# Merging the dt-rank and B/C projections of the mamba stage into one matmul group, with the dt operands moved to partitions 96 to 103

A Trainium2 kernel in raw Bass, reviewed for correctness before it was run.

## The reference

~~~python
import numpy as np
import jax
import jax.numpy as jnp
def _softmax(x, axis=-1):
    return jax.nn.softmax(x, axis=axis)
def _gelu(x):
    return jax.nn.gelu(x, approximate=True)
def _silu(x):
    return jax.nn.silu(x)
def _sigmoid(x):
    return jax.nn.sigmoid(x)
def _layernorm(x, axis=-1, eps=1e-05):
    m = jnp.mean(x, axis=axis, keepdims=True)
    v = jnp.var(x, axis=axis, keepdims=True)
    return (x - m) / jnp.sqrt(v + eps)
def _scatter_add(tgt, idx, src, axis=0):
    return tgt.at[idx].add(src)
def _segment_sum(src, seg, n):
    return jax.ops.segment_sum(src, seg, n)
kernel_name = 'mk_adj_resnorm_d4_adj_r2_83c81e'
def setup_inputs(seed: int=0):
    np.random.seed(seed)
    _w = jnp.asarray
    def _rec_inputs():
        import jax
        import jax.numpy as jnp
        _gk = jax.random.key(seed)
        x = -0.0005207 + 1.001 * jax.random.normal(jax.random.fold_in(_gk, 1), (4096, 128), jnp.float32)
        _a = jax.random.bernoulli(jax.random.fold_in(_gk, 2), 0.00390625, (4096, 4096))
        _a = jnp.logical_or(_a, jnp.swapaxes(_a, -1, -2))
        _af = _a.astype(jnp.float32)
        adj = _af
        return (x, adj)
    x, adj = _rec_inputs()
    def _L0_gnn_setup():
        import jax, jax.numpy as jnp
        import numpy as np
        N = 4096
        IN = 128
        OUT = 128
        EDGE_P = 0.004
        key = jax.random.key(seed)
        k1, k2, k3, k4 = jax.random.split(key, 4)
        node_feats = jax.random.normal(k1, (N, IN), dtype=jnp.float32)
        a = (jax.random.uniform(k2, (N, N)) < EDGE_P).astype(jnp.float32)
        adj_matrix = jnp.maximum(a, a.T)
        W = jax.random.normal(k3, (OUT, IN), dtype=jnp.float32) / np.float32(np.sqrt(IN))
        b = jax.random.normal(k4, (OUT,), dtype=jnp.float32) * 0.01
        return {'node_feats': node_feats, 'adj_matrix': adj_matrix, 'W': W, 'b': b}
    _L0_gnn_all = _L0_gnn_setup()
    _L0_gnn_in = {k: v for k, v in _L0_gnn_all.items() if k in ('W', 'b')}
    del _L0_gnn_all
    def _L1_gnn_setup():
        import jax, jax.numpy as jnp
        import numpy as np
        N = 4096
        D = 128
        DENSITY = 0.02
        key = jax.random.key(seed)
        k1, k2, k3, k4 = jax.random.split(key, 4)
        inputs = jax.random.normal(k1, (N, D), dtype=jnp.float32)
        vals = jax.random.uniform(k2, (N, N), dtype=jnp.float32, minval=0.1, maxval=1.0)
        mask = jax.random.uniform(k3, (N, N), dtype=jnp.float32) < DENSITY
        adj = jnp.where(mask, vals, 0.0)
        H_v = 0.1 * jax.random.normal(k4, (D, 1), dtype=jnp.float32)
        return {'inputs': inputs, 'adj': adj, 'H_v': H_v}
    _L1_gnn_all = _L1_gnn_setup()
    _L1_gnn_in = {k: v for k, v in _L1_gnn_all.items() if k in ('H_v',)}
    del _L1_gnn_all
    def _L2_gnn_setup():
        import jax, jax.numpy as jnp
        import numpy as np
        N = 4096
        D = 128
        CUTOFF = 1.0
        MU = 1.0
        SIGMA = 0.5
        def sensitivity(r, mu, sigma):
            return jnp.exp(-(1.0 / r - 1.0 / mu) ** 2 / (2.0 * sigma * sigma))
        key = jax.random.key(seed)
        k_z, k_d, k_w = jax.random.split(key, 3)
        z = jax.random.normal(k_z, (N, D), dtype=jnp.float32)
        dist_matrix = jax.random.uniform(k_d, (N, N), dtype=jnp.float32) * 2.0 + 0.05
        W = jax.random.normal(k_w, (D, D), dtype=jnp.float32)
        B = jnp.zeros((D,), dtype=jnp.float32)
        return {'z': z, 'dist_matrix': dist_matrix, 'W': W, 'B': B}
    _L2_gnn_all = _L2_gnn_setup()
    _L2_gnn_in = {k: v for k, v in _L2_gnn_all.items() if k in ('W', 'B')}
    del _L2_gnn_all
    def _L3_gnn_setup():
        import jax, jax.numpy as jnp
        import numpy as np
        from jax import lax
        D_MODEL = 128
        D_STATE = 16
        D_CONV = 4
        EXPAND = 2
        D_INNER = EXPAND * D_MODEL
        DT_RANK = (D_MODEL + 15) // 16
        N = 2048
        EPS = 1e-05
        def _mamba(h, w_in, conv_w, conv_b, w_xp, w_dt, b_dt, A_log, D_skip, w_out):
            L = h.shape[0]
            xz = h @ w_in
            xc, z = (xz[:, :D_INNER], xz[:, D_INNER:])
            xpad = jnp.pad(xc, ((D_CONV - 1, 0), (0, 0)))
            xconv = sum((xpad[k:k + L] * conv_w[:, k] for k in range(D_CONV))) + conv_b
            u = jax.nn.silu(xconv)
            dbc = u @ w_xp
            dt = jax.nn.softplus(dbc[:, :DT_RANK] @ w_dt + b_dt)
            B = dbc[:, DT_RANK:DT_RANK + D_STATE]
            C = dbc[:, DT_RANK + D_STATE:]
            A = -jnp.exp(A_log)
            dA = jnp.exp(dt[:, :, None] * A[None])
            dBu = dt[:, :, None] * B[:, None, :] * u[:, :, None]
            def step(hst, inp):
                dAt, dBut, Ct = inp
                hst = dAt * hst + dBut
                return (hst, hst @ Ct)
            _, ys = lax.scan(step, jnp.zeros((D_INNER, D_STATE), h.dtype), (dA, dBu, C))
            y = ys + u * D_skip
            y = y * jax.nn.silu(z)
            return y @ w_out
        key = jax.random.key(seed)
        ks = jax.random.split(key, 16)
        x = jax.random.normal(ks[0], (N, D_MODEL), dtype=jnp.float32)
        a = jax.random.uniform(ks[1], (N, N), dtype=jnp.float32)
        adj = a / a.sum(axis=1, keepdims=True)
        s = lambda fi, fo: 1.0 / np.sqrt(fi)
        gcn_w = jax.random.uniform(ks[2], (D_MODEL, D_MODEL), jnp.float32, -s(D_MODEL, 0), s(D_MODEL, 0))
        gcn_b = jnp.zeros((D_MODEL,), jnp.float32)
        ln_g = jnp.ones((D_MODEL,), jnp.float32)
        ln_b = jnp.zeros((D_MODEL,), jnp.float32)
        w_in = jax.random.normal(ks[3], (D_MODEL, 2 * D_INNER), jnp.float32) * s(D_MODEL, 0)
        conv_w = jax.random.normal(ks[4], (D_INNER, D_CONV), jnp.float32) * s(D_CONV, 0)
        conv_b = jnp.zeros((D_INNER,), jnp.float32)
        w_xp = jax.random.normal(ks[5], (D_INNER, DT_RANK + 2 * D_STATE), jnp.float32) * s(D_INNER, 0)
        w_dt = jax.random.normal(ks[6], (DT_RANK, D_INNER), jnp.float32) * s(DT_RANK, 0)
        b_dt = jnp.log(jnp.expm1(jnp.exp(jax.random.uniform(ks[7], (D_INNER,), jnp.float32, np.log(0.001), np.log(0.1)))))
        A_log = jnp.log(jnp.broadcast_to(jnp.arange(1, D_STATE + 1, dtype=jnp.float32), (D_INNER, D_STATE)))
        D_skip = jnp.ones((D_INNER,), jnp.float32)
        w_out = jax.random.normal(ks[8], (D_INNER, D_MODEL), jnp.float32) * s(D_INNER, 0)
        return dict(x=x, adj=adj, gcn_w=gcn_w, gcn_b=gcn_b, ln_g=ln_g, ln_b=ln_b, w_in=w_in, conv_w=conv_w, conv_b=conv_b, w_xp=w_xp, w_dt=w_dt, b_dt=b_dt, A_log=A_log, D_skip=D_skip, w_out=w_out)
    _L3_gnn_all = _L3_gnn_setup()
    _L3_gnn_in = {k: v for k, v in _L3_gnn_all.items() if k in ('gcn_w', 'gcn_b', 'ln_g', 'ln_b', 'w_in', 'conv_w', 'conv_b', 'w_xp', 'w_dt', 'b_dt', 'A_log', 'D_skip', 'w_out')}
    del _L3_gnn_all
    return {'x': x, 'adj': adj, 'L0_gnn_W': _L0_gnn_in['W'], 'L0_gnn_b': _L0_gnn_in['b'], 'L1_gnn_H_v': _L1_gnn_in['H_v'], 'L2_gnn_W': _L2_gnn_in['W'], 'L2_gnn_B': _L2_gnn_in['B'], 'L3_gnn_gcn_w': _L3_gnn_in['gcn_w'], 'L3_gnn_gcn_b': _L3_gnn_in['gcn_b'], 'L3_gnn_ln_g': _L3_gnn_in['ln_g'], 'L3_gnn_ln_b': _L3_gnn_in['ln_b'], 'L3_gnn_w_in': _L3_gnn_in['w_in'], 'L3_gnn_conv_w': _L3_gnn_in['conv_w'], 'L3_gnn_conv_b': _L3_gnn_in['conv_b'], 'L3_gnn_w_xp': _L3_gnn_in['w_xp'], 'L3_gnn_w_dt': _L3_gnn_in['w_dt'], 'L3_gnn_b_dt': _L3_gnn_in['b_dt'], 'L3_gnn_A_log': _L3_gnn_in['A_log'], 'L3_gnn_D_skip': _L3_gnn_in['D_skip'], 'L3_gnn_w_out': _L3_gnn_in['w_out']}
def reference(x, adj, L0_gnn_W, L0_gnn_b, L1_gnn_H_v, L2_gnn_W, L2_gnn_B, L3_gnn_gcn_w, L3_gnn_gcn_b, L3_gnn_ln_g, L3_gnn_ln_b, L3_gnn_w_in, L3_gnn_conv_w, L3_gnn_conv_b, L3_gnn_w_xp, L3_gnn_w_dt, L3_gnn_b_dt, L3_gnn_A_log, L3_gnn_D_skip, L3_gnn_w_out):
    import jax
    import jax.numpy as jnp
    def _L0_gnn_ref(node_feats, adj_matrix, W, b):
        import jax, jax.numpy as jnp
        import numpy as np
        N = 4096
        IN = 128
        OUT = 128
        EDGE_P = 0.004
        n = adj_matrix.shape[0]
        adj = adj_matrix + jnp.eye(n, dtype=adj_matrix.dtype)
        deg = jnp.sum(adj, axis=1)
        dinv = jnp.where(deg > 0, deg ** (-0.5), 0.0)
        adj_norm = dinv[:, None] * adj * dinv[None, :]
        x = node_feats @ W.T + b
        mean = jnp.mean(x, axis=0, keepdims=True)
        std = jnp.std(x, axis=0, ddof=1, keepdims=True)
        x = (x - mean) / (std + 1e-06)
        return adj_norm @ x
    def _L1_gnn_ref(inputs, adj, H_v):
        import jax, jax.numpy as jnp
        import numpy as np
        N = 4096
        D = 128
        DENSITY = 0.02
        scores = jnp.squeeze(inputs @ H_v, -1)
        mask = adj != 0.0
        logits = adj * scores[None, :]
        neg = jnp.asarray(jnp.finfo(logits.dtype).min, logits.dtype)
        logits = jnp.where(mask, logits, neg)
        m = jnp.max(logits, axis=1, keepdims=True)
        e = jnp.where(mask, jnp.exp(logits - m), 0.0)
        s = jnp.sum(e, axis=1, keepdims=True)
        weights = e / jnp.where(s > 0, s, 1.0)
        return weights @ inputs
    def _L2_gnn_ref(z, dist_matrix, W, B):
        import jax, jax.numpy as jnp
        import numpy as np
        N = 4096
        D = 128
        CUTOFF = 1.0
        MU = 1.0
        SIGMA = 0.5
        def sensitivity(r, mu, sigma):
            return jnp.exp(-(1.0 / r - 1.0 / mu) ** 2 / (2.0 * sigma * sigma))
        msg = z @ W + B
        sens = sensitivity(dist_matrix, MU, SIGMA)
        weights = jnp.where(dist_matrix < CUTOFF, sens, 0.0)
        return weights @ msg
    def _L3_gnn_ref(x, adj, gcn_w, gcn_b, ln_g, ln_b, w_in, conv_w, conv_b, w_xp, w_dt, b_dt, A_log, D_skip, w_out):
        import jax, jax.numpy as jnp
        import numpy as np
        from jax import lax
        D_MODEL = 128
        D_STATE = 16
        D_CONV = 4
        EXPAND = 2
        D_INNER = EXPAND * D_MODEL
        DT_RANK = (D_MODEL + 15) // 16
        N = 2048
        EPS = 1e-05
        def _mamba(h, w_in, conv_w, conv_b, w_xp, w_dt, b_dt, A_log, D_skip, w_out):
            L = h.shape[0]
            xz = h @ w_in
            xc, z = (xz[:, :D_INNER], xz[:, D_INNER:])
            xpad = jnp.pad(xc, ((D_CONV - 1, 0), (0, 0)))
            xconv = sum((xpad[k:k + L] * conv_w[:, k] for k in range(D_CONV))) + conv_b
            u = jax.nn.silu(xconv)
            dbc = u @ w_xp
            dt = jax.nn.softplus(dbc[:, :DT_RANK] @ w_dt + b_dt)
            B = dbc[:, DT_RANK:DT_RANK + D_STATE]
            C = dbc[:, DT_RANK + D_STATE:]
            A = -jnp.exp(A_log)
            dA = jnp.exp(dt[:, :, None] * A[None])
            dBu = dt[:, :, None] * B[:, None, :] * u[:, :, None]
            def step(hst, inp):
                dAt, dBut, Ct = inp
                hst = dAt * hst + dBut
                return (hst, hst @ Ct)
            _, ys = lax.scan(step, jnp.zeros((D_INNER, D_STATE), h.dtype), (dA, dBu, C))
            y = ys + u * D_skip
            y = y * jax.nn.silu(z)
            return y @ w_out
        h = jax.nn.relu(adj @ x @ gcn_w + gcn_b)
        mu = h.mean(-1, keepdims=True)
        var = h.var(-1, keepdims=True)
        h = (h - mu) * lax.rsqrt(var + EPS) * ln_g + ln_b
        return _mamba(h, w_in, conv_w, conv_b, w_xp, w_dt, b_dt, A_log, D_skip, w_out)
    x = _layernorm(x + _L0_gnn_ref(x, adj, L0_gnn_W, L0_gnn_b), axis=-1)
    x = _layernorm(x + _L1_gnn_ref(x, adj, L1_gnn_H_v), axis=-1)
    x = _layernorm(x + _L2_gnn_ref(x, adj, L2_gnn_W, L2_gnn_B), axis=-1)
    x = _layernorm(x + _L3_gnn_ref(x, adj, L3_gnn_gcn_w, L3_gnn_gcn_b, L3_gnn_ln_g, L3_gnn_ln_b, L3_gnn_w_in, L3_gnn_conv_w, L3_gnn_conv_b, L3_gnn_w_xp, L3_gnn_w_dt, L3_gnn_b_dt, L3_gnn_A_log, L3_gnn_D_skip, L3_gnn_w_out), axis=-1)
    return x
_drawn_inputs = setup_inputs
def setup_inputs(seed=0):
    import zlib
    import numpy as np
    out = dict(_drawn_inputs(seed))
    spreads = {'L2_gnn_B': (0.0, 0.1),
     'L3_gnn_gcn_b': (0.0, 0.34),
     'L3_gnn_ln_g': (1.0, 0.2),
     'L3_gnn_ln_b': (0.0, 0.1),
     'L3_gnn_conv_b': (0.0, 0.1),
     'L3_gnn_D_skip': (1.0, 0.2)}
    factors = {'L0_gnn_b': 8.0}
    for name, (base, spread) in spreads.items():
        noise = np.random.default_rng([zlib.crc32(name.encode()), seed]).standard_normal(out[name].shape)
        drawn = base * np.exp(spread * noise) if base else spread * noise
        out[name] = jnp.asarray(drawn.astype(out[name].dtype))
    for name, factor in factors.items():
        out[name] = (out[name] * factor).astype(out[name].dtype)
    return out
~~~

## The kernel before

This version passed the check below.

Parts that the change does not touch are left out, as marked.

~~~python
from contextlib import ExitStack
import concourse.bass as bass
from concourse import mybir
ALU = mybir.AluOpType
ACT = mybir.ActivationFunctionType
AX_X = mybir.AxisListType.X
F32 = mybir.dt.float32
BF16 = mybir.dt.bfloat16
FP8 = mybir.dt.float8e4
P = 128
N = 4096
D = 128
T = N // P
CH = 512
NC = N // CH
DI = 2 * D
NH = DI // P
S = 16
R = 8
K = 4
EPS = 1e-5
FMAX = 3.4028234663852886e38
ZW = 3 * D + 4
PW = 1024
NP = N // PW
NPIECES = T * NP
BLK = PW // P
S_RANGE = 60.0
AT_SLOTS = 4
# ... lines 30 to 44 left out
def build(nc, x, adj, W0, b0, Hv, W2, B2, gcn_w, gcn_b, ln_g, ln_b, w_in, conv_w, conv_b, w_xp,
          w_dt, b_dt, A_log, D_skip, w_out, out):
    with ExitStack() as ctx:
        def sb(name, shape, dt=F32):
            return ctx.enter_context(nc.sbuf_tensor(name, shape, dt))
        def sem(name):
            return ctx.enter_context(nc.semaphore(name))
        bank = [ctx.enter_context(nc.psum_tensor(f"bank{i}", [P, CH], F32)) for i in range(8)]
# ... lines 53 to 60 left out
        zs2 = z1f[:, 0:N]
        zs = zs2.rearrange("p (t d) -> p t d", d=D)
        lin = z2f[:, 0:N]
        slots = [z1f[:, i * PW:(i + 1) * PW] for i in range(6)] + [z2f[:, N + i * PW:N + (i + 1) * PW] for i in range(2)]
# ... lines 65 to 76 left out
        neg_half = sb("neg_half", [P, T])
        half = sb("half", [P, 1])
        deg = sb("deg", [P, T])
        dinv = sb("dinv", [P, T])
        den = sb("den", [P, T])
        st_a = sb("st_a", [P, T])
        st_b = sb("st_b", [P, T])
        bn = sb("bn", [P, NC, 6])
        mv = sb("mv", [P, 2])
        mvs = sb("mvs", [P, 4, 2])
        omv4 = sb("omv4", [P, 4, 2])
        mst = sb("mst", [P, 4, 4])
        ones_f = sb("ones_f", [1, P])
        cs = sb("cs", [P, 4])
        nmax = sb("nmax", [P, 2])
        den1 = sb("den1", [P, 4])
        miss = sb("miss", [P, NPIECES])
        srow = sb("srow", [P, T])
        srange = sb("srange", [P, 4])
        flag = sb("flag", [1, 2], mybir.dt.int32)
        gw = sb("gw", [P, P])
        gbbc = sb("gbbc", [P, P])
        lng = sb("lng", [P, 1])
        lnb = sb("lnb", [P, 1])
        win = sb("win", [P, 2 * DI])
        cw = sb("cw", [P, NH, K])
        cb = sb("cb", [P, NH])
        wxp = sb("wxp", [P, NH, R + 2 * S])
        wxp3 = sb("wxp3", [P, NH, 3, 2 * S])
        wdt = sb("wdt", [R, DI])
        bdt = sb("bdt", [P, NH])
        alog = sb("alog", [P, NH, S])
        Aneg = alog
        dsk = sb("dsk", [P, NH])
        wout = sb("wout", [P, NH, D])
        sel = sb("sel", [96, 2 * S], BF16)
        state = sb("state", [P, NH, S])
        a_row = [arena[:, i * N:(i + 1) * N] for i in range(2)]
        w_row = arena[:, 2 * N:3 * N]
        tmp_row = arena[:, 3 * N:4 * N]
        s_bc = arena[:, 4 * N:5 * N]
        xT = arena[:, 5 * N:6 * N]
        ys2 = arena[:, 6 * N:7 * N]
        ys = ys2.rearrange("p (t d) -> p t d", d=D)
        at_sb = arena[:, 7 * N:7 * N + AT_SLOTS * CH].rearrange("p (a w) -> p a w", w=CH)
        w2, b2bc = (arena[:, 7 * N + AT_SLOTS * CH + i * P:7 * N + AT_SLOTS * CH + (i + 1) * P] for i in (1, 2))
        ax_all = arena[:, 3 * N:4 * N]
        hv_rep = arena[:, 7 * N + AT_SLOTS * CH:7 * N + AT_SLOTS * CH + P]
        def bc(stat, n=T):
            return stat.unsqueeze(2).broadcast_to([P, n, D])
        s_in = sem("s_in")
        s_const = sem("s_const")
        s_fill = sem("s_fill")
        dve_seq = sem("dve_seq")
        fast_seq = sem("fast_seq")
        mam_seq = sem("mam_seq")
        w2_in = sem("w2_in")
        w_tp = sem("w_tp")
# ... lines 135 to 174 left out
        def general_sems(name):
            names = ("x_tp",
                     "x_ev",
                     "var_rdy",
                     "pow_rdy",
                     "xn_rdy",
                     "deg_used",
                     "tp_done",
                     "at_ready",
                     "mm_done",
                     "y_read",
                     "nmax_rdy", "exp_rdy", "rec_rdy", "sens_rdy",
                     "w_rdy",
                     "seq")
            g = {n: sem(f"{name}_{n}") for n in names}
            g["a_loaded"] = [sem(f"{name}_a_loaded{i}") for i in range(2)]
            return g, Count()
        class Count:
            dve = xtp = xev = var = loaded = xn = 0
        LOADS = [
            (xs[:, :, :], x.rearrange("(t p) d -> p t d", p=P)),
            (w0n[:, :], W0), (b0c[:, :], b0.rearrange("(p a) -> p a", a=1)), (hvc[:, :], Hv),
            (hv_bc[:, :], Hv.rearrange("p a -> (p a)").partition_broadcast(P)),
            (gw[:, :], gcn_w), (gbbc[:, :], gcn_b.partition_broadcast(P)),
            (lng[:, :], ln_g.rearrange("(p a) -> p a", a=1)), (lnb[:, :], ln_b.rearrange("(p a) -> p a", a=1)),
            (win[:, :], w_in),
            (cw[:, :, :], conv_w.rearrange("(h p) k -> p h k", p=P)),
            (cb[:, :], conv_b.rearrange("(h p) -> p h", p=P)),
            (wxp[:, :, :], w_xp.rearrange("(h p) k -> p h k", p=P)),
            (wdt[:, :], w_dt), (bdt[:, :], b_dt.rearrange("(h p) -> p h", p=P)),
            (alog[:, :, :], A_log.rearrange("(h p) k -> p h k", p=P)),
            (dsk[:, :], D_skip.rearrange("(h p) -> p h", p=P)),
            (wout[:, :, :], w_out.rearrange("(h p) k -> p h k", p=P)),
        ]
        ALL_IN = 16 * len(LOADS)
        adj_t = adj.rearrange("(t p) j -> t p j", p=P)
        def on_pool(p):
            return p % 3 == 1 and p < NPIECES - 4
        pool_pieces = [p for p in range(NPIECES) if on_pool(p)]
        dve_pieces = [p for p in range(NPIECES) if not on_pool(p)]
        with nc.Block() as block:
            @block.sync
            def _(sp):
                for dst, src in LOADS:
                    sp.dma_start(dst, src, allow_slow_non_contiguous=True).then_inc(s_in, 16)
                for p in range(NPIECES):
                    k = p % len(slots)
                    if p >= len(slots):
                        old = p - len(slots)
                        sp.wait_ge(q_rdy, old + 1)
                        if on_pool(old):
                            sp.wait_ge(dif_sum, pool_pieces.index(old) + 1)
                        else:
                            sp.wait_ge(counted, dve_pieces.index(old) + 1)
                    sp.dma_start(slots[k], adj_t[p // NP][:, (p % NP) * PW:(p % NP + 1) * PW])\
                        .then_inc(landed[k], 16)
            @block.gpsimd
            def _(pool):
# ... lines 233 to 294 left out
                pe.wait_ge(mis_col, 1)
                nc.tensor.matmul(bank[7][0:1, 0:1], cs[:, 3:4], half[:, :], start=True, stop=True).then_inc(mis_tot, 1)
            @block.scalar
            def _(act):
                for g in range(NC):
                    act.wait_ge(p_tp, g + 1)
                    nc.scalar.copy(x_scr[:, g * CH:(g + 1) * CH], bank[g % 2][:, :]).then_inc(p_ev, 1)
                for c in range(NC):
                    act.wait_ge(lin_ps, c + 1)
                    nc.scalar.activation(lin[:, c * CH:(c + 1) * CH], bank[2 + c % 2][:, :], ACT.Identity,
                                         bias=b0c[:, :]).then_inc(lin_sb, 1)
                act.wait_ge(s_in, ALL_IN)
                for p in range(NPIECES):
                    act.wait_ge(q_tp, p + 1)
                    nc.scalar.copy(big[:, p * PW:(p + 1) * PW], bank[p % 4][:, :].bitcast(BF16), saturate=False)\
                        .then_inc(at_rdy, 1)
                    if p >= 2 and on_pool(p - 2):
                        a = slots[(p - 2) % len(slots)]
                        act.wait_ge(dif_rdy, pool_pieces.index(p - 2) + 1)
                        act.wait_ge(miss0, 1)
                        nc.scalar.activation(a, a, ACT.Abs, accum_out=miss[:, p - 2:p - 1]).then_inc(dif_sum, 1)
            @block.vector
            def _(dve):
                seq = Chain(dve, dve_seq)
                dve.wait_ge(w_tp, 1)
                nc.vector.tensor_copy(w0T[:, :], bank[4][:, 0:P]).then_inc(w_ev, 1)
                dve.wait_ge(s_in, ALL_IN)
                for k in range(3):
                    nc.vector.tensor_copy(wxp3[:, :, k, :], wxp[:, :, R:R + 2 * S])
                def binary(p):
                    a, k = slots[p % len(slots)], p % len(slots)
                    dve.wait_ge(landed[k], 16 * (p // len(slots) + 1))
                    if p >= 2:
                        dve.wait_ge(q_tp, p - 1)
                        if on_pool(p - 2):
                            dve.wait_ge(dif_rdy, pool_pieces.index(p - 2) + 1)
                        else:
                            dve.wait_ge(counted, dve_pieces.index(p - 2) + 1)
                    nc.vector.tensor_scalar(q01[:, p % 2, :], a, 1.0, None, ALU.is_equal).then_inc(q_rdy, 1)
                def compare(p):
                    if not on_pool(p):
                        a = slots[p % len(slots)]
                        dve.wait_ge(q_rdy, p + 1)
                        nc.vector.scalar_tensor_tensor(out=a, in0=a, scalar=1.0, in1=q01[:, p % 2, :],
                                                       op0=ALU.mult, op1=ALU.not_equal,
                                                       accum_out=miss[:, p:p + 1]).then_inc(counted, 1)
                nc.vector.memset(miss[:, :], 0.0).then_inc(miss0, 1)
                dve.wait_ge(miss0, 1)
                binary(0)
                for p in range(NPIECES):
                    if p + 1 < NPIECES:
                        binary(p + 1)
                    compare(p)
                    if p == 20:
                        for c in range(NC):
                            dve.wait_ge(lin_sb, c + 1)
                            seq(nc.vector.bn_stats(bn[:, c, :], lin[:, c * CH:(c + 1) * CH]))
# ... lines 352 to 366 left out
        def v4(ap):
            return ap.rearrange("p (q d) -> p q d", d=D)
        fast_count = []
        def fast_layer0():
            with nc.Block() as block:
# ... lines 372 to 404 left out
                def _(act):
                    for g in range(NC):
                        for part in range(2):
                            act.wait_ge(f_res, 2 * g + 1 + part)
                            nc.scalar.copy(z1[:, 4 * g:4 * g + 4, part * D:(part + 1) * D],
                                           v4(tmp[g % 2][part])).then_inc(f_hi, 1)
                @block.vector
# ... lines 412 to 471 left out
        def fast_rest():
            with nc.Block() as block:
# ... lines 474 to 493 left out
                def _(act):
                    nc.scalar.activation(wt[:, :], srow[:, :], ACT.Exp, bias=srange[:, 0:1]).then_inc(f_w, 1)
                    for g in range(NC):
                        for part in range(2):
                            act.wait_ge(e_res, 2 * g + 1 + part)
                            nc.scalar.copy(z2[:, 4 * g:4 * g + 4, part * D:(part + 1) * D],
                                           v4(tmp[g % 2][part])).then_inc(e_hi, 1)
                @block.vector
# ... lines 502 to 570 left out
        def general_start(G, count):
            with nc.Block() as block:
# ... lines 573 to 595 left out
                def _(dve):
# ... lines 597 to 609 left out
                    seq(nc.vector.scalar_tensor_tensor(out=dinv[:, :], in0=deg[:, :], scalar=0.0, in1=st_b[:, :],
                                                       op0=ALU.is_gt, op1=ALU.mult))
                    seq(nc.vector.tensor_tensor(zs, zs, bc(dinv[:, :]), ALU.mult))
                    count.dve = seq.total + seq.n
            count.xtp, count.xev, count.var, count.loaded = NC, NC, 1, 8 * T
        def a_pass(G, count, turn, kind, rhs):
# ... lines 616 to 625 left out
            with nc.Block() as block:
# ... lines 627 to 671 left out
                def _(act):
                    def tile(r, par, first):
# ... lines 674 to 682 left out
                        for g in range(8):
                            act.wait_ge(G["tp_done"], t * 8 + (g + 1))
                            if not (first and base == 0 and r == 0 and g < AT_SLOTS):
                                act.wait_ge(G["mm_done"], t * 8 + (g + 1 - AT_SLOTS))
                            nc.scalar.copy(at_sb[:, g % AT_SLOTS, :], bank[g % 2][:, :]).then_inc(G["at_ready"], 1)
                    tiles(act, tile)
                @block.vector
# ... lines 690 to 733 left out
        def layer_end(G, count, layer):
            var0 = count.var
            with nc.Block() as block:
                @block.vector
                def _(dve):
                    seq = Chain(dve, G["seq"])
                    seq.total = seq.base = count.dve
                    if layer == 0:
                        seq(nc.vector.tensor_tensor(ys, ys, zs, ALU.add))
                        seq(nc.vector.tensor_tensor(ys, ys, bc(dinv[:, :]), ALU.mult))
                    if layer == 1:
# ... lines 745 to 764 left out
        def transposed(G, count, what):
# ... lines 766 to 768 left out
            with nc.Block() as block:
# ... lines 770 to 775 left out
                def _(dve):
# ... lines 777 to 786 left out
                    for g in range(NC if what != "product" else 0):
# ... lines 788 to 790 left out
                        else:
                            ins = nc.vector.tensor_tensor(zs[:, 4 * g:4 * g + 4, :], v4(bank[2 + g % 2][:, :]),
                                                          b2bc.unsqueeze(1).broadcast_to([P, 4, D]), ALU.add)
                        ins.then_inc(G["x_ev"], 1)
# ... lines 795 to 818 left out
            count.xev += both
        names = ("ax_ps ax_sb h_ps h_rdy hvar hrstd hn hT_ps hT_sb xz_ps xz_sb conv_rdy carried u_rdy dbc_ps "
                 "dtr_rdy bc_rdy dt_ps sp_abs sp_exp sp_ln dt_rdy dtu_rdy b_ps b_rdy c_ps cs_rdy dA_rdy dBu_rdy scanned kept "
                 "prod_v prod_p summed yz_rdy o_ps o_read ovar orstd o_rdy o_out osb_free A_rdy").split()
        m = {n: sem("m_" + n) for n in names}
        def region(k):
            return [arena[:, k * N + i * CH:k * N + (i + 1) * CH] for i in range(8)]
        at = [0]
        def cut(n, dt=F32, parts=P):
            v = z2f[0:parts, at[0]:at[0] + n]
            at[0] += n
            return v
        hbuf, hT, e0, e1, ln1 = (cut(CH) for _ in range(5))
        wk = [[cut(CH) for _ in range(3)] for _ in range(NH)]
        xcp = [cut(CH + K - 1), qf[:, CH:2 * CH + K - 1]]
        assert at[0] <= T * ZW // 2
        osb = qf[:, 0:CH]
        tmp = osb
        hmv = mvs
        xs2 = xs[:, :, :].rearrange("p t d -> p (t d)")
        def mamba(m, fused):
            def pool_n(c):
                return POOL_C if fused and c >= 1 else ()
            def before(c, n, on_pool):
                if not fused:
                    return 0 if on_pool else c * (NH * S) + n * NH
                total = 0
                for k in range(c + 1):
                    for j in range(S if k < c else n):
                        total += NH * ((j in pool_n(k)) == on_pool)
                return total
            def at_(c, per, k):
                return c * per + k
            def own(c):
                v = region(c if fused else 0)
                return dict(u=v[0:2], dt=v[2:4], zs=v[4:6], ax=v[7], ln=[v[6], ln1], dtr=v[6][0:R, :],
                            dtu=[v[6], z1s[c % 2 if fused else 0]], bc3=v[7][0:96, 0:CH // 2].bitcast(BF16))
            z1s = [z1f[:, i * CH:(i + 1) * CH] for i in range(12)]
            dA, b_sb, c_sb, yz = [z1s[2:4], z1s[4:6]], z1s[6:8], z1s[8:10], z1s[10:12]
            ev = [e0, e1]
            def slot(c, h, n):
                return (wk[h] + [(hbuf, hT)[h], ev[h]])[n % slots_of(c)]
            def slots_of(c):
                return 5 if fused and c >= 1 else 3
            def summing(c, turn):
                n = turn - 1
                return [k for k in (n, n - 2) if 0 <= k < S and (k in pool_n(c)) == (k < n)]
            def summed(c, n):
                if not fused:
                    return at_(c, NH * S, n * NH)
                order = [k for turn in range(S + 1) for k in summing(c, turn)]
                return c * NH * S + order.index(n) * NH
            def pe_prep(pe, c, step):
                o = own(c)
                if step == 1:
                    pe.wait_ge(m["ax_sb"], c + 1)
                    if fused and c:
                        pe.wait_ge(m["hT_sb"], c)
                    for q in range(4):
                        nc.tensor.matmul(bank[6][:, q * P:(q + 1) * P], o["ax"][:, q * P:(q + 1) * P], gw[:, :],
                                         start=True, stop=False)
                        last = nc.tensor.matmul(bank[6][:, q * P:(q + 1) * P], ones_f[0:1, :], gbbc[0:1, :],
                                                start=False, stop=True)
                    last.then_inc(m["h_ps"], 1)
                elif step == 2:
                    pe.wait_ge(m["hn"], c + 1)
                    for q in range(4):
                        last = nc.tensor.transpose(bank[6][:, q * P:(q + 1) * P], hbuf[:, q * P:(q + 1) * P],
                                                   ident[:, :])
                    last.then_inc(m["hT_ps"], 1)
                elif step in (3, 4):
                    if step == 3:
                        pe.wait_ge(m["hT_sb"], c + 1)
                        if fused and c:
                            pe.wait_ge(m["sp_abs"], c * 2 * NH)
                    for i, b in enumerate((5, 7)):
                        k = 2 * (step - 3) + i
                        if step == 4:
                            pe.wait_ge(m["xz_sb"], at_(c, 4, i + 1))
                        nc.tensor.matmul(bank[b][:, :], win[:, k * P:(k + 1) * P], hT, start=True, stop=True)\
                            .then_inc(m["xz_ps"], 1)
                elif step == 5:
                    pe.wait_ge(m["u_rdy"], at_(c, NH, NH))
                    for h in range(NH):
                        last = nc.tensor.matmul(bank[5][0:96, :], wxp3[:, h, :, :].rearrange("p k n -> p (k n)"),
                                                o["u"][h], start=(h == 0), stop=(h == NH - 1))
                    last.then_inc(m["dbc_ps"], 1)
                    for h in range(NH):
                        last = nc.tensor.matmul(bank[7][0:R, :], wxp[:, h, 0:R], o["u"][h],
                                                start=(h == 0), stop=(h == NH - 1))
                    last.then_inc(m["dbc_ps"], 1)
                else:
                    pe.wait_ge(m["dtr_rdy"], c + 1)
                    pe.wait_ge(m["bc_rdy"], c + 1)
                    for h, b in enumerate((5, 7)):
                        nc.tensor.matmul(bank[b][:, :], wdt[:, h * P:(h + 1) * P], o["dtr"], start=True, stop=True)\
                            .then_inc(m["dt_ps"], 1)
            def pe_b(pe, c, n):
                if n == 0:
                    pe.wait_ge(m["bc_rdy"], c + 1)
                    if fused and c:
                        pe.wait_ge(m["b_rdy"], c * S)
                else:
                    pe.wait_ge(m["b_rdy"], at_(c, S, n))
                nc.tensor.matmul(bank[2][:, :], sel[:, n:n + 1].broadcast_to([96, P]), own(c)["bc3"],
                                 start=True, stop=True).then_inc(m["b_ps"], 1)
            def c_read(eng, c, n):
                k, j = (c, n - 2) if n >= 2 else (c - 1, n - 2 + S)
                if n < 2 and (not fused or c == 0):
                    return
                if j in pool_n(k):
                    eng.wait_ge(m["cs_rdy"], (before(k, j, True) + NH) // NH)
                else:
                    eng.wait_ge(m["prod_v"], before(k, j, False) + NH)
            def pe_c(pe, c, n):
                c_read(pe, c, n)
                nc.tensor.matmul(bank[3 + n % 2][:, :], sel[:, S + n:S + n + 1].broadcast_to([96, P]), own(c)["bc3"],
# ... lines 936 to 953 left out
            def l3_bank(k):
                return bank[k % 2]
            def pe_l3(pe, k, lo, hi):
                if lo == 0 and k >= 2:
# ... lines 958 to 962 left out
                if hi == 3 * T:
                    last.then_inc(m["ax_ps"], 1)
            def act_prep(act, c, step):
                o = own(c)
                if step == 0:
                    act.wait_ge(m["ax_ps"], c + 1)
                    nc.scalar.copy(o["ax"], l3_bank(c)[:, :]).then_inc(m["ax_sb"], 1)
                elif step == 1:
                    act.wait_ge(m["h_ps"], c + 1)
                    nc.scalar.activation(hbuf, bank[6][:, :], ACT.Relu).then_inc(m["h_rdy"], 1)
                elif step == 2:
                    act.wait_ge(m["hT_ps"], c + 1)
                    nc.scalar.activation(hT, bank[6][:, :], ACT.Identity, bias=lnb[:, :], scale=lng[:, :])\
                        .then_inc(m["hT_sb"], 1)
                elif step == 3:
                    act.wait_ge(m["carried"], at_(c, NH, NH))
                    for k, b in enumerate((5, 7)):
                        act.wait_ge(m["xz_ps"], at_(c, 4, k + 1))
                        nc.scalar.copy(xcp[k][:, K - 1:], bank[b][:, :]).then_inc(m["xz_sb"], 1)
                elif step == 4:
                    for k, b in enumerate((5, 7)):
                        act.wait_ge(m["xz_ps"], at_(c, 4, k + 3))
                        nc.scalar.activation(o["zs"][k], bank[b][:, :], ACT.Silu).then_inc(m["xz_sb"], 1)
                elif step == 5:
                    for h in range(NH):
                        act.wait_ge(m["conv_rdy"], at_(c, NH, h + 1))
                        nc.scalar.activation(o["u"][h], o["u"][h], ACT.Silu).then_inc(m["u_rdy"], 1)
                elif step == 6:
                    act.wait_ge(m["dbc_ps"], at_(c, 2, 2))
                    nc.scalar.copy(o["dtr"], bank[7][0:R, :]).then_inc(m["dtr_rdy"], 1)
                else:
                    if fused and c:
                        act.wait_ge(m["dt_rdy"], c * NH)
                    for h, b in enumerate((5, 7)):
                        act.wait_ge(m["dt_ps"], at_(c, NH, h + 1))
                        nc.scalar.activation(o["dt"][h], bank[b][:, :], ACT.Relu, bias=bdt[:, h:h + 1])\
                            .then_inc(m["sp_abs"], 1)
                        nc.scalar.activation(ev[h], bank[b][:, :], ACT.Abs, bias=bdt[:, h:h + 1])\
                            .then_inc(m["sp_abs"], 1)
                    for h in range(NH):
                        act.wait_ge(m["sp_abs"], at_(c, 2 * NH, 2 * h + 2))
                        nc.scalar.activation(ev[h], ev[h], ACT.Exp, scale=-1.0).then_inc(m["sp_exp"], 1)
                    for h in range(NH):
                        act.wait_ge(m["sp_exp"], at_(c, NH, h + 1))
                        nc.scalar.activation(o["ln"][h], ev[h], ACT.Ln, bias=1.0).then_inc(m["sp_ln"], 1)
            def act_main(act, c, n):
                o = own(c)
                if n == 0:
                    act.wait_ge(m["dt_rdy"], at_(c, NH, NH))
                    if fused and c == 0:
                        act.wait_ge(m["ax_ps"], NC)
                for h in range(NH):
                    if n >= 2:
                        act.wait_ge(m["scanned"], at_(c, NH * S, (n - 2) * NH + h + 1))
                    elif fused and c:
                        act.wait_ge(m["scanned"], c * NH * S + (n - 2) * NH + h + 1)
                    nc.scalar.activation(dA[h][n % 2], o["dt"][h], ACT.Exp, scale=Aneg[:, h, n:n + 1])\
                        .then_inc(m["dA_rdy"], 1)
                act.wait_ge(m["b_ps"], at_(c, S, n + 1))
                if n >= 2:
                    act.wait_ge(m["dBu_rdy"], at_(c, NH * S, (n - 1) * NH))
                elif fused and c:
                    act.wait_ge(m["dBu_rdy"], c * NH * S + (n - 1) * NH)
                nc.scalar.copy(b_sb[n % 2], bank[2][:, :]).then_inc(m["b_rdy"], 1)
                if n in pool_n(c):
                    act.wait_ge(m["c_ps"], at_(c, S, n + 1))
                    j = before(c, n, True) // NH
                    if j >= 2:
                        act.wait_ge(m["prod_p"], (j - 1) * NH)
                    nc.scalar.copy(c_sb[j % 2], bank[3 + n % 2][:, :]).then_inc(m["cs_rdy"], 1)
            def pool_prep(pool, c, step):
                o = own(c)
# ... lines 1035 to 1038 left out
                else:
                    if fused and c == 0:
                        pool.wait_ge(m["ax_ps"], NC)
                    for h in range(NH):
                        pool.wait_ge(m["dt_rdy"], at_(c, NH, h + 1))
                        if fused and c >= 2 and h:
                            pool.wait_ge(m["dBu_rdy"], (c - 1) * NH * S)
                        nc.gpsimd.tensor_tensor(o["dtu"][h], o["dt"][h], o["u"][h], ALU.mult).then_inc(m["dtu_rdy"], 1)
            def pool_c(pool, c, n):
                j = before(c, n, True) // NH
# ... lines 1049 to 1072 left out
            def stats(seq, buf, mv4, k, ready):
                if fused:
# ... lines 1075 to 1077 left out
                    nc.vector.tensor_scalar(mst[:, k, :], mv4[:, :, 1], EPS, None, ALU.add).then_inc(ready, 1)
                    return
                seq(nc.vector.tensor_reduce(mst[:, k, :], v4(buf), AX_X, ALU.add))
                seq(nc.vector.tensor_scalar(mst[:, k, :], mst[:, k, :], 1.0 / D, None, ALU.mult))
# ... lines 1082 to 1086 left out
            def normed(seq, buf, mv4, k, done):
                if not fused:
                    nc.vector.tensor_tensor(v4(buf), v4(buf), bc(mst[:, k + 1, :], 4), ALU.mult).then_inc(done, 1)
                    return
                for q in range(4):
                    ins = nc.vector.tensor_scalar(buf[:, q * D:(q + 1) * D], buf[:, q * D:(q + 1) * D],
# ... lines 1093 to 1096 left out
                    else:
                        ins.then_inc(done, 1)
            def dve_prep(dve, seq, c, step):
                o = own(c)
                if step == 1:
                    dve.wait_ge(m["h_rdy"], c + 1)
                    stats(seq, hbuf, hmv, 0, m["hvar"])
                elif step == 2:
                    dve.wait_ge(m["hrstd"], c + 1)
                    normed(seq, hbuf, hmv, 0, m["hn"])
                elif step in (3, 4):
                    h = step - 3
                    dve.wait_ge(m["xz_sb"], at_(c, 4, h + 1))
                    cv = o["u"][h]
                    seq(nc.vector.tensor_scalar(cv, xcp[h][:, 0:CH], cw[:, h, 0:1], cb[:, h:h + 1], ALU.mult, ALU.add))
                    for k in range(1, K):
                        ins = nc.vector.scalar_tensor_tensor(out=cv, in0=xcp[h][:, k:k + CH], scalar=cw[:, h, k:k + 1],
                                                             in1=cv, op0=ALU.mult, op1=ALU.add)
                        if k < K - 1:
                            seq(ins)
                        else:
                            ins.then_inc(m["conv_rdy"], 1)
                    if h == NH - 1:
                        dve.wait_ge(m["conv_rdy"], at_(c, NH, NH))
                        for x in xcp:
                            nc.vector.tensor_copy(x[:, 0:K - 1], x[:, CH:CH + K - 1]).then_inc(m["carried"], 1)
                elif step == 5:
                    b3, rest = o["bc3"], tmp[0:96, :]
                    dve.wait_ge(m["dbc_ps"], at_(c, 2, 1))
                    seq(nc.vector.tensor_copy(b3, bank[5][0:96, :]))
                    seq(nc.vector.tensor_tensor(rest, bank[5][0:96, :], b3, ALU.subtract))
                    seq(nc.vector.tensor_copy(b3[32:64, :], rest[32:64, :]))
                    seq(nc.vector.tensor_copy(b3[64:96, :], rest[64:96, :]))
                    seq(nc.vector.tensor_tensor(rest[64:96, :], rest[64:96, :], b3[64:96, :], ALU.subtract))
                    nc.vector.tensor_copy(b3[64:96, :], rest[64:96, :]).then_inc(m["bc_rdy"], 1)
                else:
                    h = step - 6
                    dt = o["dt"][h]
                    if h == 0:
                        dve.wait_ge(m["bc_rdy"], c + 1)
                    else:
                        dve.wait_ge(m["dt_rdy"], at_(c, NH, h))
                    dve.wait_ge(m["sp_ln"], at_(c, NH, h + 1))
                    seq(nc.vector.tensor_scalar(tmp, ev[h], 1.0, -1.0, ALU.add, ALU.add))
                    nc.vector.tensor_tensor(dt, dt, o["ln"][h], ALU.add).then_inc(mam_seq, 1)
                    seq.n += 1
                    seq(nc.vector.tensor_tensor(tmp, ev[h], tmp, ALU.subtract))
                    nc.vector.tensor_tensor(dt, dt, tmp, ALU.add).then_inc(m["dt_rdy"], 1)
            def dve_main(dve, c, n):
                for h in range(NH):
                    dve.wait_ge(m["dA_rdy"], at_(c, NH * S, n * NH + h + 1))
                    dve.wait_ge(m["dBu_rdy"], at_(c, NH * S, n * NH + h + 1))
                    w = slot(c, h, n)
                    nc.vector.tensor_tensor_scan(w, dA[h][n % 2], w, state[:, h, n:n + 1], ALU.mult, ALU.add)\
                        .then_inc(m["scanned"], 1)
                for h in range(NH):
                    dve.wait_ge(m["scanned"], at_(c, NH * S, n * NH + h + 1))
# ... lines 1154 to 1161 left out
            def dve_gate(dve, seq, c):
                o = own(c)
                for h in range(NH):
                    dve.wait_ge(m["summed"], at_(c, NH * S, (S - 1) * NH + h + 1))
                    seq(nc.vector.scalar_tensor_tensor(out=yz[h], in0=o["u"][h], scalar=dsk[:, h:h + 1],
                                                       in1=bank[h][:, :], op0=ALU.mult, op1=ALU.add))
                    nc.vector.tensor_tensor(yz[h], yz[h], o["zs"][h], ALU.mult).then_inc(m["yz_rdy"], 1)
            def dve_out(dve, seq, c, step):
                if step == 1:
# ... lines 1171 to 1180 left out
            with nc.Block() as block:
# ... lines 1182 to 1198 left out
                def _(pe):
                    if not fused:
                        with pe.Fori(0, NC) as c:
# ... lines 1202 to 1213 left out
                            pe_out(pe, c)
                        return
                    for t in range(TURNS):
                        per = 3 * T // PER
# ... lines 1218 to 1242 left out
                def _(act):
# ... lines 1244 to 1247 left out
                    if not fused:
                        with act.Fori(0, NC) as c:
                            act.wait_ge(m["osb_free"], c + 1)
                            nc.scalar.copy(own(c)["ax"], ax_all[:, bass.ds(c * CH, CH)]).then_inc(m["ax_sb"], 1)
                            for step in range(1, 8):
                                act_prep(act, c, step)
                            for n in range(S):
                                act_main(act, c, n)
                        return
                    for t in range(-TURNS, NC * S):
                        if t >= 0:
# ... lines 1259 to 1262 left out
                def _(pool):
                    if not fused:
                        with pool.Fori(0, NC) as c:
# ... lines 1266 to 1269 left out
                            pool_out(pool, c)
                        return
                    for t in range(-TURNS, NC * S):
                        c, n = t // S, t % S
# ... lines 1274 to 1285 left out
                def _(dve):
# ... lines 1287 to 1290 left out
                    if not fused:
                        with dve.Fori(0, NC) as c:
# ... lines 1293 to 1301 left out
                            seq.leave(NC)
                        return
                    for t in range(-TURNS, NC * S):
                        c, n = t // S, t % S
# ... lines 1306 to 1316 left out
        PER = 6
        TURNS = PER * NC
        STEPS = {"PE": [(1, 1), (3, 2), (4, 3), (5, 4), (7, 5), (8, 6)],
# ... lines 1320 to 1322 left out
        AHEAD = {"PE": 1, "ACT": 2, "POOL": 1, "DVE": 0}
        POOL_C = (2, 5, 8, 11)
        def tasks(engine, t):
            found = []
            for k in range(NC):
                for after, step in STEPS[engine]:
# ... lines 1329 to 1331 left out
                    if turn == t:
                        found.append((k, step))
            return found
        def enter_branch():
            for engine in (nc.sync, nc.scalar, nc.vector, nc.gpsimd, nc.tensor):
# ... lines 1337 to 1341 left out
        with nc.Else():
            enter_branch()
            G, count = general_sems("g")
            general_start(G, count)
            a_pass(G, count, 0, "plain", zs)
            layer_end(G, count, 0)
        near = nc.values_load(flag[0:1, 1:2], min_val=0, max_val=1)
# ... lines 1349 to 1352 left out
        with nc.Else():
# ... lines 1354 to 1358 left out
            transposed(G, count, "messages")
            a_pass(G, count, 1, "sens", zs)
            layer_end(G, count, 2)
            a_pass(G, count, 2, "plain", xs)
            transposed(G, count, "product")
            mamba(m, False)
_INS = ['x', 'adj', 'L0_gnn_W', 'L0_gnn_b', 'L1_gnn_H_v', 'L2_gnn_W', 'L2_gnn_B', 'L3_gnn_gcn_w', 'L3_gnn_gcn_b',
        'L3_gnn_ln_g', 'L3_gnn_ln_b', 'L3_gnn_w_in', 'L3_gnn_conv_w', 'L3_gnn_conv_b', 'L3_gnn_w_xp', 'L3_gnn_w_dt',
        'L3_gnn_b_dt', 'L3_gnn_A_log', 'L3_gnn_D_skip', 'L3_gnn_w_out']
_OUTS = [((N, D), 'float32')]
def kernel(**inputs):
# ... lines 1370 to 1375 left out
    for name in _INS:
        a = _np.ascontiguousarray(inputs[name])
        arrays[f"in_{name}_dram"] = a
        args.append(nc.dram_tensor(f"in_{name}_dram", a.shape, _mybir.dt.from_np(a.dtype), kind="ExternalInput").ap())
    for i, (shape, dtype) in enumerate(_OUTS):
        dt = _mybir.dt.from_np(_np.dtype(dtype))
        args.append(nc.dram_tensor(f"out_{i}_dram", shape, dt, kind="ExternalOutput").ap())
    build(nc, *args)
    r = _run(nc, [arrays], core_ids=[0])
    got = tuple(r.results[0][f"out_{i}_dram"] for i in range(len(_OUTS)))
    return got[0]
~~~

## The change

Each chunk of the mamba stage ran two matmul groups over `u`: one for three stacked copies of B and C into bank 5, and one for the eight dt-rank rows into bank 7. The new version widens `wxp3` to `6 * S + R` columns, so a single accumulation over the `NH` halves yields all 104 rows in bank 5. `wdt` and `dtr` move to partitions 96 to 103, so the rows can be copied out in place and fed to the dt matmul. This saves `NH` matmuls per chunk and one semaphore increment.

~~~diff
--- before.py
+++ after.py
@@ -101,10 +101,11 @@
         win = sb("win", [P, 2 * DI])
         cw = sb("cw", [P, NH, K])
         cb = sb("cb", [P, NH])
         wxp = sb("wxp", [P, NH, R + 2 * S])
-        wxp3 = sb("wxp3", [P, NH, 3, 2 * S])
-        wdt = sb("wdt", [R, DI])
+        wxp3 = sb("wxp3", [P, NH, 6 * S + R])
+        wdt_mem = sb("wdt", [6 * S + R, DI])
+        wdt = wdt_mem[6 * S:6 * S + R, :]
         bdt = sb("bdt", [P, NH])
         alog = sb("alog", [P, NH, S])
         Aneg = alog
         dsk = sb("dsk", [P, NH])
@@ -200,9 +201,9 @@
             (win[:, :], w_in),
             (cw[:, :, :], conv_w.rearrange("(h p) k -> p h k", p=P)),
             (cb[:, :], conv_b.rearrange("(h p) -> p h", p=P)),
             (wxp[:, :, :], w_xp.rearrange("(h p) k -> p h k", p=P)),
-            (wdt[:, :], w_dt), (bdt[:, :], b_dt.rearrange("(h p) -> p h", p=P)),
+            (wdt, w_dt), (bdt[:, :], b_dt.rearrange("(h p) -> p h", p=P)),
             (alog[:, :, :], A_log.rearrange("(h p) k -> p h k", p=P)),
             (dsk[:, :], D_skip.rearrange("(h p) -> p h", p=P)),
             (wout[:, :, :], w_out.rearrange("(h p) k -> p h k", p=P)),
         ]
@@ -319,9 +320,9 @@
                 dve.wait_ge(w_tp, 1)
                 nc.vector.tensor_copy(w0T[:, :], bank[4][:, 0:P]).then_inc(w_ev, 1)
                 dve.wait_ge(s_in, ALL_IN)
                 for k in range(3):
-                    nc.vector.tensor_copy(wxp3[:, :, k, :], wxp[:, :, R:R + 2 * S])
+                    nc.vector.tensor_copy(wxp3[:, :, k * 2 * S:(k + 1) * 2 * S], wxp[:, :, R:R + 2 * S])
                 def binary(p):
                     a, k = slots[p % len(slots)], p % len(slots)
                     dve.wait_ge(landed[k], 16 * (p // len(slots) + 1))
                     if p >= 2:
@@ -850,9 +851,9 @@
             def at_(c, per, k):
                 return c * per + k
             def own(c):
                 v = region(c if fused else 0)
-                return dict(u=v[0:2], dt=v[2:4], zs=v[4:6], ax=v[7], ln=[v[6], ln1], dtr=v[6][0:R, :],
+                return dict(u=v[0:2], dt=v[2:4], zs=v[4:6], ax=v[7], ln=[v[6], ln1], dtr=v[6][6 * S:6 * S + R, :],
                             dtu=[v[6], z1s[c % 2 if fused else 0]], bc3=v[7][0:96, 0:CH // 2].bitcast(BF16))
             z1s = [z1f[:, i * CH:(i + 1) * CH] for i in range(12)]
             dA, b_sb, c_sb, yz = [z1s[2:4], z1s[4:6]], z1s[6:8], z1s[8:10], z1s[10:12]
             ev = [e0, e1]
@@ -899,13 +900,9 @@
                             .then_inc(m["xz_ps"], 1)
                 elif step == 5:
                     pe.wait_ge(m["u_rdy"], at_(c, NH, NH))
                     for h in range(NH):
-                        last = nc.tensor.matmul(bank[5][0:96, :], wxp3[:, h, :, :].rearrange("p k n -> p (k n)"),
-                                                o["u"][h], start=(h == 0), stop=(h == NH - 1))
-                    last.then_inc(m["dbc_ps"], 1)
-                    for h in range(NH):
-                        last = nc.tensor.matmul(bank[7][0:R, :], wxp[:, h, 0:R], o["u"][h],
+                        last = nc.tensor.matmul(bank[5][0:6 * S + R, :], wxp3[:, h, :], o["u"][h],
                                                 start=(h == 0), stop=(h == NH - 1))
                     last.then_inc(m["dbc_ps"], 1)
                 else:
                     pe.wait_ge(m["dtr_rdy"], c + 1)
@@ -987,10 +984,10 @@
                     for h in range(NH):
                         act.wait_ge(m["conv_rdy"], at_(c, NH, h + 1))
                         nc.scalar.activation(o["u"][h], o["u"][h], ACT.Silu).then_inc(m["u_rdy"], 1)
                 elif step == 6:
-                    act.wait_ge(m["dbc_ps"], at_(c, 2, 2))
-                    nc.scalar.copy(o["dtr"], bank[7][0:R, :]).then_inc(m["dtr_rdy"], 1)
+                    act.wait_ge(m["dbc_ps"], c + 1)
+                    nc.scalar.copy(o["dtr"], bank[5][6 * S:6 * S + R, :]).then_inc(m["dtr_rdy"], 1)
                 else:
                     if fused and c:
                         act.wait_ge(m["dt_rdy"], c * NH)
                     for h, b in enumerate((5, 7)):
@@ -1121,9 +1118,9 @@
                         for x in xcp:
                             nc.vector.tensor_copy(x[:, 0:K - 1], x[:, CH:CH + K - 1]).then_inc(m["carried"], 1)
                 elif step == 5:
                     b3, rest = o["bc3"], tmp[0:96, :]
-                    dve.wait_ge(m["dbc_ps"], at_(c, 2, 1))
+                    dve.wait_ge(m["dbc_ps"], c + 1)
                     seq(nc.vector.tensor_copy(b3, bank[5][0:96, :]))
                     seq(nc.vector.tensor_tensor(rest, bank[5][0:96, :], b3, ALU.subtract))
                     seq(nc.vector.tensor_copy(b3[32:64, :], rest[32:64, :]))
                     seq(nc.vector.tensor_copy(b3[64:96, :], rest[64:96, :]))
~~~

## The check

The check is the build for the chip, then a run in the instruction-level simulator with its race detector on. The run must end, and the outputs must be finite and agree with the reference within bounds. The ways it can end:

A. it passes
B. a data race: two accesses to the same memory (SBUF, PSUM or DRAM) that nothing orders, a PSUM bank conflict among them
C. a semaphore race: a wait that different increments can meet, or an increment or clear that is not ordered with a wait and can change what the wait sees
D. deadlock or hang: instructions wait on each other for ever, whether the build finds the cycle, the simulator stops, or the run times out
E. NaN or inf turns up in an output or on the way
F. wrong values: finite, but they differ from the reference by more than the check allows
G. a read of memory that was never written or still holds another tile's data, or an access out of bounds
H. the build refuses the kernel: no space, an operand or instruction that the hardware rules do not allow, or a check of the builder such as low-precision accumulation
I. the chip stops the program with an error

## The review, before the run

**Initialisation of `wxp3` (least trust).** The tensor is now `sb("wxp3", [P, NH, 6 * S + R])`. With S = 16 and R = 8 that is 104 columns per half.

Its only writer is the setup loop on the vector engine: `for k in range(3)` with `nc.vector.tensor_copy(wxp3[:, :, k * 2 * S:(k + 1) * 2 * S], wxp[:, :, R:R + 2 * S])`. The three trips write columns 0–31, 32–63 and 64–95. Columns 96–103 should hold `wxp[:, :, 0:R]`, and nothing copies them. `def binary(p)` follows the loop directly.

The load list still fills `wxp`, not `wxp3`. The omitted code is unchanged, and it was written for a four-dimensional `wxp3` of exactly 96 columns per half, so it cannot fill the new ones. The old reader of the dt weights, `wxp[:, h, 0:R]`, is deleted, so `wxp`'s first eight columns now have no visible reader.

The new matmul takes `wxp3[:, h, :]`, all 104 columns, as its stationary operand. On the first chunk it therefore reads 128 × 8 never-written fp32 values for each half. The simulator holds NaN there.

Rows 96–103 of bank 5 become NaN. `nc.scalar.copy(o["dtr"], bank[5][6 * S:6 * S + R, :])` carries them into the dt matmul, which contracts over those eight rows and spoils every row of `dt`. From there `dA`, `dtu`, the scan and the output follow. Rows 0–95 stay sound, because each output row depends on its own weight column. Both the fused and the general path run this step, so no branch avoids it.

**`dbc_ps` counts.** One increment per chunk now, from the matmul with h = 1. ACT step 6 and DVE step 5 both wait for `c + 1`. The counts agree for c = 0..7, and no visible wait keeps the old factor of two.

**Bank 5 reuse.** The merged group writes after `u_rdy`, which ACT raises after its step 4 read of bank 5. The dt matmul overwrites bank 5 only after both `dtr_rdy` and `bc_rdy` reach `c + 1`, which covers the ACT and DVE readers. Safe.

**ACT and DVE reading bank 5 together.** This is new. DVE reads partitions 0–95 (quadrants 0–2) and ACT reads 96–103 (quadrant 3). The Trainium skill's PSUM page says that different quadrants of one bank may be accessed at the same time. A checker that goes by whole bank could object, but the rule allows it.

**Bank 7.** Step 5 no longer touches it. Its last reader before the dt matmul is ACT's `zs` activation, which precedes `u_rdy` and `dtr_rdy`. Safe.

**Tile positions.** `wdt` and `dtr` both start at partition 96 with K = 8. The Trainium skill's TensorE page permits starts at 0/32/64/96, and both operands agree. The output of 104 rows from partition 0 fits the array, and 512 fp32 columns fill one bank. ACT reads and writes partitions 96–103 in the same lanes.

**`dtr` and `ln[0]` share `v[6]`.** ACT's Ln into `v[6]` comes after its waits on `dt_ps` for both halves, so both matmuls have read `dtr` by then. Moving the rows within `v[6]` does not change this order.

**`wdt` load.** The DMA destination is an [8, 256] slice matching `w_dt`. It is still one entry in `LOADS`, so `ALL_IN` holds.

**Space.** `wxp3` grows by 64 bytes per partition, and `wdt` keeps its bytes per partition. A refusal for space is unlikely.

The order of the dt-rank sums is unchanged, so numerics would be fine with the weights present. The uncertainty is whether the fault is reported as an unwritten read or as the NaN it delivers.

Chances: A 2%, B 3%, C 1%, D 1%, E 35%, F 2%, G 50%, H 5%, I 1%.

Forecast: G

## The result

The version read memory that it had not written, or went out of bounds.

~~~text
RuntimeError: Attempt to read data for sbuf tensor wxp3 (id: 46) accessed memory that's partially uninitialized
~~~

## The repair

A later version passed the same check. Against the failing version:

~~~diff
--- before.py
+++ after.py
@@ -316,18 +316,19 @@
                         nc.scalar.activation(a, a, ACT.Abs, accum_out=miss[:, p - 2:p - 1]).then_inc(dif_sum, 1)
             @block.vector
             def _(dve):
                 seq = Chain(dve, dve_seq)
                 dve.wait_ge(w_tp, 1)
                 nc.vector.tensor_copy(w0T[:, :], bank[4][:, 0:P]).then_inc(w_ev, 1)
                 dve.wait_ge(s_in, ALL_IN)
                 for k in range(3):
                     nc.vector.tensor_copy(wxp3[:, :, k * 2 * S:(k + 1) * 2 * S], wxp[:, :, R:R + 2 * S])
+                nc.vector.tensor_copy(wxp3[:, :, 6 * S:], wxp[:, :, 0:R])
                 def binary(p):
                     a, k = slots[p % len(slots)], p % len(slots)
                     dve.wait_ge(landed[k], 16 * (p // len(slots) + 1))
                     if p >= 2:
                         dve.wait_ge(q_tp, p - 1)
                         if on_pool(p - 2):
                             dve.wait_ge(dif_rdy, pool_pieces.index(p - 2) + 1)
                         else:
                             dve.wait_ge(counted, dve_pieces.index(p - 2) + 1)
~~~

## Why

**The fault.** The change widens the packed weights to `wxp3 = sb("wxp3", [P, NH, 6 * S + R])`. With S = 16 and R = 8 that is 104 columns for each of the two halves. The only visible writer is still the setup loop on the vector engine:

`nc.vector.tensor_copy(wxp3[:, :, k * 2 * S:(k + 1) * 2 * S], wxp[:, :, R:R + 2 * S])`

Its trips k = 0, 1, 2 write columns 0–31, 32–63 and 64–95. Columns 96–103 get nothing in either half, so 16 of the 208 values in each partition stay unwritten.

The old code needed no such columns. It took the dt-rank weights straight from the loaded tensor, as `wxp[:, h, 0:R]`, in a matmul of its own. The change deletes that matmul and passes `wxp3[:, h, :]` to the merged one, which writes `bank[5][0:6 * S + R, :]`. The operand covers all 104 columns: 96 written and 8 not.

That matches the tool's words, "sbuf tensor wxp3" and "partially uninitialized". The simulator refused the read, so nothing downstream was reached: neither NaN in bank 5 nor a bad `dt`.

**The repair.** It is one line, placed after the loop:

`nc.vector.tensor_copy(wxp3[:, :, 6 * S:], wxp[:, :, 0:R])`

It writes columns 96–103 of both halves from the same eight columns of `wxp` that the deleted matmul used. It stands behind `dve.wait_ge(s_in, ALL_IN)`, as the three older copies do, so `wxp` has been loaded by then. Like them it carries no increment of its own, and the version with it passed the check.

This is a cure and does not merely silence the check. A memset of the eight columns would also have removed the uninitialised read, but rows 96–103 would then be zero and the dt projection would lose its input (not run). The copy supplies the right weights, and outputs that agree with the reference bear that out.

The other lines of the diff are context. All the rest of the change is kept as it was: `dtr` and `wdt` at partition 96, the `dbc_ps` waits for `c + 1`, and the scalar and vector engines both reading bank 5. The passing run shows that none of these needed repair for this check.

**What is not settled.** The message names the tensor but no instruction, chunk or half. The step 5 matmul is the only reader of `wxp3` visible in the failing version. In code order its first use is c = 0, h = 0, but the message does not confirm that. Whether the fused or the general path ran is not shown either. Both come to the same `pe_prep` line.

## On a chip

Yes, by the code: the matmul would take whatever bytes those eight columns held as dt-rank weights, rows 96–103 of bank 5 would be wrong, and the dt matmul contracts over them, so `dt` would be wrong in every channel and the output after it. Nothing shown says what SBUF holds there or that a chip would report an error, and no chip run is shown.

## The review in hindsight

The review was right in both cause and letter. The deciding step was to list the columns that the unchanged loop writes ("0–31, 32–63 and 64–95") against the 104 that the new operand reads. It then noticed that `wxp[:, :, 0:R]` had lost its only visible reader.

It closed the left-out lines by arguing that code written for a four-dimensional `wxp3` "cannot fill the new ones". That is a little too strong, since a whole-tensor write need not name four dimensions. The one-line repair bears the conclusion out.

It also followed NaN through `dtr`, `dt` and the scan and gave E 35%. The run stopped at the operand read, so that chain never began. The doubt it left over a checker that goes by whole bank for bank 5 did not matter for this kernel: the later version kept the sharing and passed, though nothing shown says whether the two reads overlapped in time.

## What to carry to other kernels

When a packed weight tensor is widened to merge two matmuls, list the column ranges its writers fill and compare their union with the range the new operand reads. When a change deletes the only reader of a slice, find where those values now enter the computation. Fill new columns with the values they stand for, because a plain memset would remove an uninitialised read and leave the arithmetic wrong.
